# A change to a kernel

A Trainium2 kernel in raw Bass for eight cores. Each change is traced through the code before it is run; then its result is given, and at the end why.

## The inputs

From the reference program:

~~~python
kernel_name = 'mk_prb_d1_jaxref_2048_5a4065'
def setup_inputs(seed: int = 0):
    np.random.seed(seed)
    _w = jnp.asarray
    def _L0_attn_setup():
        import jax, jax.numpy as jnp
        import numpy as np
        NUM_HEADS = 16
        LN_EPS = 1e-05
        def _rope(x):
            S, D = (x.shape[-2], x.shape[-1])
            rot = D // 2
            inv_freq = 1.0 / 10000.0 ** (jnp.arange(0, rot, 2, dtype=jnp.float32) / rot)
            ang = jnp.arange(S, dtype=jnp.float32)[:, None] * inv_freq[None, :]
            ang = jnp.repeat(ang, 2, axis=-1)
            cos, sin = (jnp.cos(ang), jnp.sin(ang))
            xr, xp = (x[..., :rot], x[..., rot:])
            x1, x2 = (xr[..., 0::2], xr[..., 1::2])
            rot_half = jnp.stack((-x2, x1), axis=-1).reshape(xr.shape)
            xr = xr * cos + rot_half * sin
            return jnp.concatenate([xr, xp], axis=-1)
        key = jax.random.key(seed)
        k1, k2, k3 = jax.random.split(key, 3)
        B, S, D = (4, 2048, 2048)
        X = jax.random.normal(k1, (B, S, D), dtype=jnp.float32)
        ln_w = jnp.ones((D,), dtype=jnp.float32)
        ln_b = jnp.zeros((D,), dtype=jnp.float32)
        W_in = jax.random.normal(k2, (D, 3 * D), dtype=jnp.float32) * 0.02
        W_out = jax.random.normal(k3, (D, D), dtype=jnp.float32) * 0.02
        return {'X': X, 'ln_w': ln_w, 'ln_b': ln_b, 'W_in': W_in, 'W_out': W_out}
    _L0_attn_in = _L0_attn_setup()
    def _L0_ffn_setup():
        import jax, jax.numpy as jnp
        import numpy as np
        ZERO_POINT = 128.0
        def _dequant(wq, scale):
            return (wq.astype(jnp.float32) - ZERO_POINT) * scale[:, None]
        key = jax.random.key(seed)
        ks = jax.random.split(key, 7)
        H, I = (2048, 8192)
        B, S = (2, 2048)
        hidden_state = jax.random.normal(ks[0], (B, S, H), dtype=jnp.float32)
        gate_w = jax.random.randint(ks[1], (I, H), 0, 256, dtype=jnp.int32)
        up_w = jax.random.randint(ks[2], (I, H), 0, 256, dtype=jnp.int32)
        down_w = jax.random.randint(ks[3], (H, I), 0, 256, dtype=jnp.int32)
        gate_scale = jax.random.uniform(ks[4], (I,), dtype=jnp.float32) * 0.02
        up_scale = jax.random.uniform(ks[5], (I,), dtype=jnp.float32) * 0.02
        down_scale = jax.random.uniform(ks[6], (H,), dtype=jnp.float32) * 0.02
        return {'hidden_state': hidden_state, 'gate_w': gate_w, 'gate_scale': gate_scale, 'up_w': up_w, 'up_scale': up_scale, 'down_w': down_w, 'down_scale': down_scale}
    _L0_ffn_in = _L0_ffn_setup()
    _d = {
        "L0_attn_X": _L0_attn_in["X"],
        "L0_attn_ln_w": _L0_attn_in["ln_w"],
        "L0_attn_ln_b": _L0_attn_in["ln_b"],
        "L0_attn_W_in": _L0_attn_in["W_in"],
        "L0_attn_W_out": _L0_attn_in["W_out"],
        "L0_ffn_gate_w": _L0_ffn_in["gate_w"],
        "L0_ffn_gate_scale": _L0_ffn_in["gate_scale"],
        "L0_ffn_up_w": _L0_ffn_in["up_w"],
        "L0_ffn_up_scale": _L0_ffn_in["up_scale"],
        "L0_ffn_down_w": _L0_ffn_in["down_w"],
        "L0_ffn_down_scale": _L0_ffn_in["down_scale"],
    }
    _x0 = _d["L0_attn_X"]
    _d["L0_attn_X"] = jax.random.normal(jax.random.fold_in(jax.random.key(seed), 1), (4, 2048, 2048), dtype=_x0.dtype)
    del _x0
    return _d
~~~

## The kernel

This version passes the check below. Parts that the changes do not touch are left out, as marked.

~~~python
import math
from contextlib import ExitStack
import numpy as np
import ml_dtypes
import concourse.bass as bass
import concourse.mybir as mybir
from concourse.bass_utils import run_bass_kernel_spmd
F32 = mybir.dt.float32
BF16 = mybir.dt.bfloat16
AF = mybir.ActivationFunctionType
ALU = mybir.AluOpType
AX = mybir.AxisListType
BF = ml_dtypes.bfloat16
B, S, D, NH, DH, II = 4, 2048, 2048, 16, 128, 8192
ND = D // 128
NT = S // 128
NTO = 8
NI = II // 128
NJ = 64
SCALE = 1.0 / math.sqrt(DH)
EPS = 1e-5
# ... lines 22 to 31 left out
PLACE = [{t: i for i, t in enumerate(ts)} for ts in TILES]
TURNS = [[t for t in ts if t[0][1:] == "R"] for ts in TILES]
DEN_STEP = [5] * 7 + [7]
def plan_of(p):
    work = []
    for i, (kind, t) in enumerate(TILES[p]):
        work += [(0.5 if kind == "V" else 1.0, ("mm", i, c)) for c in range(ND)]
        if kind[1:] == "P":
            work.append((0.0, ("turn", i // 2)))
    total, done, steps = sum(w for w, _ in work), 0.0, [[] for _ in range(64)]
    for w, item in work:
        step = min(63, int(64 * done / total))
        steps[step].append(item)
# ... lines 45 to 49 left out
FILL = [[] for _ in range(64)]
_ORDER = ([(_k, _h) for _k in (0, 1) for _h in range(12)] + [(_k, _h) for _k in (0, 1) for _h in (12, 13)]
          + [(_k, _h) for _k in range(2, 8) for _h in range(14)])
for _i, _item in enumerate(_ORDER):
    FILL[2 + _i * 61 // len(_ORDER)].append(_item)
LATE = [8, 9, 10, 11, 0, 12, 1, 2, 13, 3, 4, 14, 5, 6, 15, 7] + list(range(16, 32))
WHOLE = [sum(_t >= 8 for _t in LATE[:_i + 1]) for _i in range(32)]
BEGUN = [_i + 1 - WHOLE[_i] for _i in range(32)]
PRODUCTS = [(1, 4), (3, 0), (0, 3), (4, 2), (2, 1), (5, 5), (6, 6)]
CASTS = [[[] for _ in range(64)] for _ in range(7)]
for _g in range(7):
    for _q in range(8):
        CASTS[_g][1 + 2 * _q].append(("w", 24 * (_g + 1) + 16 + _q))
        if _g < 6:
            CASTS[_g][17 + 2 * _q].append(("w", 24 * (_g + 2) + _q))
            CASTS[_g][41 + 2 * _q].append(("w", 24 * (_g + 2) + 8 + _q))
    for _q in range(10 if _g < 6 else 4):
        CASTS[_g][44 + 2 * _q].append(("o", 10 * _g + _q))
PARTS = [("w", _n) for _n in range(40)] + [_part for _steps in CASTS for _step in _steps for _part in _step]
RING = {_part: _i for _i, _part in enumerate(PARTS)}
# ... lines 70 to 72 left out
COMING = list(range(13)) + [15, 13, 14]
ORD = [COMING.index(_t) for _t in range(16)]
BY_SCALAR, BY_POOL = [(3, 4), (5, 5), (7, 7), (7, 8)], [(0, 1), (3, 3), (4, 5), (8, 8)]
LAST = [3, 3, 3, 2]
BY_VECTOR = [(1, 3, 5, 7), (0, 1, 3, 5, 7, 9, 11, 13), (1, 4, 7, 10, 13), (1, 4, 7, 10, 13)]
# ... lines 78 to 83 stand in the diff
        d = {}
        def din(name, shape, dtype):
            d[name] = nc.dram_tensor(name, shape, dtype, kind="ExternalInput").ap()
        din("xb", [S, D], F32)
        din("wip", [24, 128, 4096], F32)
# ... lines 89 to 95 stand in the diff
        din("lnbc", [128, ND], F32)
        din("gscp", [128, NI], F32)
        din("uscp", [128, NI], F32)
        din("dsp", [4, 128, 512], F32)
        din("idf", [128, 128], F32)
        d["out"] = nc.dram_tensor("out", [NTO * 128, D], F32, kind="ExternalOutput").ap()
        d["xns"] = nc.dram_tensor("xns", [1024, D], BF16, kind="Internal").ap()
        d["accs"] = nc.dram_tensor("accs", [NTO * 128, D], F32, kind="Internal").ap()
        d["wobs"] = nc.dram_tensor("wobs", [4, 128, 8192], BF16, kind="Internal").ap()
        d["hs"] = nc.dram_tensor("hs", [14, 128, 2048], BF16, kind="Internal").ap()
        d["ctxs"] = nc.dram_tensor("ctxs", [NH, 128, 1024], BF16, kind="Internal").ap()
        self.d = d
        def at(name, shape, dtype, offset):
            return nc.alloc_sbuf_tensor_at(name, shape, dtype, offset=offset)
# ... lines 110 to 114 left out
        self.nmr = at("nmr_sb", [128, NT], F32, c + 2880)
        self.r1p = at("r1p", [128, NT], F32, c + 2944)
# ... lines 117 to 157 left out
        self.xt = [at(f"xt{t}", [128, D], F32, o) for t, o in enumerate(xt_at)]
        self.y = [at(f"y{i}", [128, D], BF16, o) for i, o in enumerate((124672, 202496, 218880, 222976))]
        self.ctxf = at("ctxf", [128, NH * 1024], BF16, a)
        self.early = [at(f"early{i}", [128, 512], F32, a + 32768 + 2048 * i) for i in range(8)]
# ... lines 162 to 168 stand in the diff
        self.su = at("su", [128, 2048], F32, 149248)
# ... lines 170 to 184 stand in the diff
        self.pst = b[2:6]
        self.psc = b[2:4]
        self.pcx = b[4:6]
        self.pm2 = b[6]
        self.pmi = b[7]
        self.po = b[0:4]
        sem = lambda name: st.enter_context(nc.semaphore(name))
# ... lines 192 to 198 left out
        self.s_vself = sem("s_vself")
# ... lines 200 to 241 left out
        self.s_r1p = sem("s_r1p")
# ... lines 243 to 247 left out
        self.s_pr = sem("s_pr")
        self.s_m = sem("s_m")
        self.s_sn = sem("s_sn")
        self.s_c = sem("s_c")
        self.s_f = sem("s_f")
# ... lines 253 to 268 stand in the diff
        return 28 * p + PLACE[p][tile] + 1
    def sync(self, e):
        d = self.d
        self.load_x(e, 0)
        for i, (name, dst) in enumerate([("lnwc", self.lnw), ("lnbc", self.lnb), ("idf", self.idf)]):
            e.dma_start(out=dst[:, :], in_=d[name][:, :]).then_inc(self.s_const[i], 16)
# ... lines 275 to 319 left out
        for i, (name, dst) in enumerate([("gscp", self.gsc), ("uscp", self.usc)]):
            e.dma_start(out=dst[:, :], in_=d[name][:, :]).then_inc(self.s_const[3 + i], 16)
# ... lines 322 to 359 left out
        self.load_job(e, 0)
        e.wait_ge(self.s_bc, 5)
        self.load_job(e, 1)
        e.wait_ge(self.s_po, 16)
        self.load_wob(e, 3)
        for j in range(2, NJ):
# ... lines 366 to 392 stand in the diff
        for q in range(8):
            self.load_wpart(e, 8 * j + q)
    def load_wpart(self, e, n):
        self.load_part(e, ("w", n))
    def load_part(self, e, part):
        i, (kind, n) = RING[part], part
        if i >= 4:
            before = PARTS[i - 4]
            if before[0] == "w":
                e.wait_ge(self.s_wc, before[1] + 1)
            else:
                self.store_part(e, before)
        src = (self.d["wip"][n // 8, :, n % 8 * 512:(n % 8 + 1) * 512] if kind == "w"
               else self.d["wop"][n // 16, :, n % 16 * 512:(n % 16 + 1) * 512])
        e.dma_start(out=self.wf32[i % 4][:, :], in_=src).then_inc(self.s_wl[i % 4], 16)
# ... lines 408 to 412 left out
    def load_turns(self, e, t):
        for name, dst in (("cosp", self.cos), ("sinp", self.sin)):
            e.dma_start(out=dst[:, t * 512:(t + 1) * 512], in_=self.d[name][:, t * 512:(t + 1) * 512]
# ... lines 416 to 432 left out
    def load_rows(self, e, dst, f, t):
        e.dma_start_transpose(out=dst[:, :, :],
                              in_=self.d["xns"][t * 512:(t + 1) * 512, f * 1024:(f + 1) * 1024]
                              ).then_inc(self.s_xl, 16)
    def load_wob(self, e, fg):
        for q in range(2):
            e.wait_ge(self.s_ws[q], 16 * 8 * (fg + 1))
        e.dma_start(out=self.wob[fg][:, :], in_=self.d["wobs"][fg, :, :]).then_inc(self.s_wob[fg], 16)
# ... lines 441 to 456 stand in the diff
        self.out_tensor(e)
        self.gate_tensor(e)
        self.down_tensor(e)
    def first_tensor(self, e):
        e.wait_ge(self.s_const[2], 16)
        e.wait_ge(self.s_bs, 2)
        for _ in range(40):
# ... lines 464 to 643 left out
    def out_tensor(self, e):
# ... lines 645 to 656 left out
        for i in range(4, 32):
# ... lines 658 to 663 left out
            first = 14 if LATE[i] < 8 else 0
            for h in range(first, NH):
                self.outproj(e, i, h, first)
    def outproj(self, e, i, h, first):
        fg, tb = LATE[i] // NTO, LATE[i] % NTO
        m = e.matmul(self.po[i % 4][:, :], self.ctxf[:, h * 1024 + tb * 128:h * 1024 + (tb + 1) * 128],
                     self.wob[fg][:, h * 512:(h + 1) * 512], start=(h == first), stop=(h == NH - 1))
        if h == NH - 1:
            m.then_inc(self.s_po, 1)
    def gate_tensor(self, e):
        e.wait_ge(self.s_bc, 5)
        for j in range(NJ):
            e.wait_ge(self.s_pr, j + 1)
            for i, (w, b) in enumerate(PRODUCTS):
                n = 7 * j + i
                if n >= 8:
                    self.taken_tensor(e, n - 8)
                elif n < 4:
                    e.wait_ge(self.s_poe, WHOLE[28 + n])
                for c in range(8):
                    m = e.matmul(self.bank[n % 8][:, :], self.wc[j % 2][:, w * 1024 + c * 128:w * 1024 + (c + 1) * 128],
                                 self.bc[b][:, c, :], start=(c == 0), stop=(c == 7))
                m.then_inc(self.s_m, 1)
    def taken_tensor(self, e, n):
        j, i = n // 7, n % 7
        if i in (0, 2, 5, 6):
            e.wait_ge(self.s_sn, 4 * j + {0: 1, 2: 2, 5: 3, 6: 4}[i])
# ... lines 691 to 722 stand in the diff
    def vector(self, e):
        for dst, val in ((self.halves, 0.0), (self.ones_f, 1.0), (self.eps_c, EPS),
                         (self.eps2_c, EPS * EPS)):
            e.memset(dst[:, :], val).then_inc(self.s_vconst, 1)
# ... lines 727 to 735 left out
    def first_vector(self, e):
# ... lines 737 to 746 left out
        e.tensor_scalar(self.xt[7][:, :], self.xt[7][:, :], self.ngm[:, 7:8], self.sc[:, 7:8], ALU.add, ALU.mult
# ... lines 748 to 782 left out
    def stats_vector(self, e, t):
# ... lines 784 to 793 left out
        e.tensor_scalar(self.ngm[:, t:t + 1], self.mv[:, t, 0:1], -1.0, None, ALU.mult).then_inc(self.s_ng, 1)
    def odd_vector(self, e, k, cs):
        for c in cs:
            n = 16 * k + c
            e.wait_ge(self.s_tr, n + 1)
            e.tensor_scalar(self.xn2[k][:, c * 512:(c + 1) * 512], self.pst[n % 4][:, :], self.lnw[:, c:c + 1],
                            self.lnb[:, c:c + 1], ALU.mult, ALU.add).then_inc(self.s_td, 1)
    def turn_vector(self, e, p, r):
# ... lines 802 to 812 left out
        dst, size = (self.q2[p % 2], 1024) if kind[0] == "Q" else (self.k2[p % 2], 2048)
# ... lines 814 to 826 left out
    def bound_vector(self, e, p):
# ... lines 828 to 830 left out
        e.wait_ge(self.s_vself, self.nv)
        self.vmark(e.tensor_add(self.qm[:, :], self.qm[:, :], self.km[:, :]))
        e.wait_ge(self.s_vself, self.nv)
# ... lines 834 to 862 left out
    def sum_vector(self, e, u, part):
# ... lines 864 to 874 left out
        if part == 2:
            e.wait_ge(self.s_sm, 3 * u + 3)
            self.vmark(e.tensor_add(t[:, 0:1024], t[:, 0:1024], t[:, 1024:2048]))
            e.wait_ge(self.s_vself, self.nv)
# ... lines 879 to 881 left out
    def scale_vector(self, e, u):
# ... lines 883 to 889 left out
        if g < 7:
            if g >= 2:
                e.wait_ge(self.s_cd[h % 2], 16 * (g - 1))
            dst, o = self.ctx[g % 2], h % 2 * 1024 + qg * 512
        else:
            dst, o = self.ctxf, h * 1024 + qg * 512
        e.tensor_mul(dst[:, o:o + 512], self.pcx[u % 2][:, :], self.rb[:, :]).then_inc(self.s_cx, 1)
    def out_vector(self, e):
# ... lines 898 to 907 left out
        e.tensor_scalar(self.r1p[:, 0:NTO], self.rstd[:, 0:NTO], 1.0, None, ALU.add)
        e.tensor_mul(self.nmr[:, 0:NTO], self.ngm[:, 0:NTO], self.rstd[:, 0:NTO]).then_inc(self.s_r1p, 1)
        e.wait_ge(self.s_po, 24)
        self.prep_first(e, 0)
        self.prep_second(e, 0)
    def rows_of_products(self, e, lo, hi):
        e.wait_ge(self.s_xl, 64)
        x1t, x2u, x1u, x2t = self.bc[0], self.bc[1], self.x1u, self.x2t
        for dst, one, two, op in ((2, x1t, x2u, ALU.add), (3, x1u, x2u, ALU.subtract), (4, x2t, x1t, ALU.subtract),
                                  (5, x1t, x1u, ALU.add), (6, x2t, x2u, ALU.add))[lo:hi]:
            e.tensor_tensor(self.bc[dst][:, :, :], one[:, :, :], two[:, :, :], op).then_inc(self.s_bc, 1)
# ... lines 919 to 934 stand in the diff
        e.tensor_add(wc[:, 2048:4096], wr[:, 0:2048], wc[:, 0:2048])
    def prep_second(self, e, j):
        wr, wc = self.wr[j % 2], self.wc[j % 2]
        e.tensor_add(wc[:, 4096:5120], wc[:, 0:1024], wc[:, 1024:2048])
        e.tensor_tensor(wc[:, 5120:6144], wr[:, 1024:2048], wc[:, 0:1024], ALU.subtract)
        e.tensor_tensor(wc[:, 6144:7168], wr[:, 0:1024], wc[:, 1024:2048], ALU.subtract).then_inc(self.s_pr, 1)
    def gate_vector(self, e):
        for j in range(NJ):
            p = j // 2
# ... lines 944 to 950 stand in the diff
                e.wait_ge(self.s_h, 2 * p if j % 2 else 2 * p - 2)
            e.tensor_add(c2t, b[:, :], self.sd[:, :]).then_inc(self.s_c, 1)
            if j + 1 < NJ:
                self.prep_second(e, j + 1)
            e.wait_ge(self.s_sn, 4 * j + 2)
            e.wait_ge(self.s_m, 7 * j + 4)
            e.tensor_add(c2u, a[:, :], self.scg[:, :]).then_inc(self.s_c, 1)
            e.tensor_add(c1t, a[:, :], self.sd[:, :]).then_inc(self.s_c, 1)
            e.wait_ge(self.s_c, 6 * j + 2)
            e.tensor_tensor(c2u, c2u, b[:, :], ALU.subtract).then_inc(self.s_c, 1)
            e.wait_ge(self.s_m, 7 * j + 5)
# ... lines 962 to 995 stand in the diff
    def scalar(self, e):
        self.first_scalar(e)
        self.attn_scalar(e)
# ... lines 999 to 1056 left out
    def scale_scalar(self, e, t):
        e.wait_ge(self.s_mv, ORD[t] + 1)
        self.amark(e.activation(self.lnv[:, t:t + 1], self.mv[:, t:t + 1, 1], AF.Ln, bias=self.eps2_c[:, :],
                                scale=1.0 + EPS))
        e.wait_ge(self.s_aself, self.na)
        e.activation(self.sc[:, t:t + 1], self.lnv[:, t:t + 1], AF.Exp, scale=-0.5).then_inc(self.s_sc, 1)
    def row_scalar(self, e, t, size):
        e.wait_ge(self.s_sc, ORD[t] + 1)
        e.wait_ge(self.s_ng, ORD[t] + 1)
        self.amark(e.activation(self.nm[:, t:t + 1], self.sc[:, t:t + 1], AF.Identity, scale=self.ngm[:, t:t + 1]))
        e.wait_ge(self.s_aself, self.na)
        e.activation(self.xt[t][:, 0:size], self.xt[t][:, 0:size], AF.Identity, bias=self.nm[:, t:t + 1],
                     scale=self.sc[:, t:t + 1]).then_inc(self.s_xha, 1)
    def dev_scalar(self, e, k):
# ... lines 1071 to 1074 left out
        e.activation(self.rstd[:, lo:hi], self.ln2[:, lo:hi], AF.Exp, scale=-0.5).then_inc(self.s_rs, 1)
    def chunks_scalar(self, e, k, cs):
        for c in cs:
            n = 16 * k + c
            e.wait_ge(self.s_tr, n + 1)
            e.activation(self.xn2[k][:, c * 512:(c + 1) * 512], self.pst[n % 4][:, :], AF.Identity,
                         bias=self.lnb[:, c:c + 1], scale=self.lnw[:, c:c + 1]).then_inc(self.s_te, 1)
    def made_scalar(self, e, kind, t):
        self.evict_scalar(e, 0, PLACE[0][kind, t])
    def evict_scalar(self, e, p, i):
        kind, t = TILES[p][i]
        n = 28 * p + i
        src = self.pj[n % 2]
        e.wait_ge(self.s_pj, n + 1)
        if kind == "V":
            if p >= 2:
                e.wait_ge(self.s_av, 64 * (p - 1))
            e.activation(self.v2[p % 2][:, t * 256:(t + 1) * 256], src[:, 0:256], AF.Copy).then_inc(self.s_ev, 1)
        elif kind[1] == "R":
# ... lines 1094 to 1099 left out
            e.activation(self.rraw[r % 2][:, :], src[:, :], AF.Copy).then_inc(self.s_ev, 1)
        else:
            dst, size = (self.q2[p % 2], 1024) if kind[0] == "Q" else (self.k2[p % 2], 2048)
# ... lines 1103 to 1105 left out
            e.activation(dst[0:64, size + t * 512:size + t * 512 + 512], src[64:128, :], AF.Copy).then_inc(self.s_ev, 1)
    def attn_scalar(self, e):
        for n in range(64 * 8):
# ... lines 1109 to 1117 left out
            e.activation(self.ebig[:, kb * 512:kb * 512 + 512], self.psc[n % 2][:, :], AF.Exp,
                         bias=self.biasc[g % 2][:, hh:hh + 1], scale=SCALE).then_inc(self.s_ex, 1)
# ... lines 1120 to 1123 left out
            else:
                for k, h in FILL[s]:
                    if h == 13:
                        e.wait_ge(self.s_pf, k + 1)
                        e.activation(self.early[k][:, :], self.po[k % 2][:, :], AF.Copy).then_inc(self.s_pp, 1)
    def out_scalar(self, e):
        for i in range(32):
            t, fg = LATE[i] % NTO, LATE[i] // NTO
            dst = self.d["accs"][t * 128:(t + 1) * 128, fg * 512:(fg + 1) * 512]
            if fg == 0:
                e.wait_ge(self.s_poa, BEGUN[i])
                e.dma_start(out=dst, in_=self.early[t][:, :]).then_inc(self.s_ae, 16)
            else:
# ... lines 1137 to 1140 left out
                e.activation(self.xst[n % 8][:, :], self.po[i % 4][:, :], AF.Copy).then_inc(self.s_poe, 1)
                e.wait_ge(self.s_poe, n + 1)
                e.dma_start(out=dst, in_=self.xst[n % 8][:, :]).then_inc(self.s_as[n % 8], 16)
    def gate_scalar(self, e):
# ... lines 1145 to 1149 left out
        for j in range(NJ):
            d, c, f, g = (self.bank[(7 * j + i) % 8] for i in (0, 2, 5, 6))
            if j:
                self.finish_scalar(e, j - 1, 3)
            e.wait_ge(self.s_m, 7 * j + 1)
            if j:
                e.wait_ge(self.s_c, 6 * (j - 1) + 3)
            e.activation(self.sd[:, :], d[:, :], AF.Copy).then_inc(self.s_sn, 1)
            if j:
                self.finish_scalar(e, j - 1, 0)
            e.wait_ge(self.s_m, 7 * j + 3)
            if j:
                e.wait_ge(self.s_ad, 2 * j)
            e.activation(self.scg[:, :], c[:, :], AF.Copy).then_inc(self.s_sn, 1)
            self.finish_scalar(e, j, 2)
            self.finish_scalar(e, j, 1)
            e.wait_ge(self.s_m, 7 * j + 6)
            if j:
                e.wait_ge(self.s_ad, 2 * j - 1)
            e.activation(self.sf[:, :], f[:, :], AF.Copy).then_inc(self.s_sn, 1)
            e.wait_ge(self.s_m, 7 * j + 7)
            e.activation(self.scg[:, :], g[:, :], AF.Copy).then_inc(self.s_sn, 1)
        self.finish_scalar(e, NJ - 1, 3)
        self.finish_scalar(e, NJ - 1, 0)
    def finish_scalar(self, e, j, t):
        p, up = j // 2, j % 2
        dst = (self.su if up else self.sg[p % 2])[:, t * 512:(t + 1) * 512]
        if t in (1, 2):
            e.wait_ge(self.s_c, 6 * j + (5 if t == 1 else 1))
        else:
            e.wait_ge(self.s_ad, 2 * j + (2 if t == 0 else 1))
        scale = (self.usc if up else self.gsc)[:, 2 * p + t // 2:2 * p + t // 2 + 1]
# ... lines 1182 to 1213 stand in the diff
            self.cast_part(e, ("w", q))
        self.row_pool(e, 4, 0)
        self.y_pool(e, 0)
        self.y_pool(e, 1)
# ... lines 1218 to 1255 left out
        for j in range(NJ):
            p = j // 2
            dst = self.su if j % 2 else self.sg[p % 2]
            c1t, c2u = dst[:, 0:512], dst[:, 1536:2048]
# ... lines 1260 to 1265 left out
            if j % 2 == 0:
                continue
            h = self.hres[p] if p < 16 else self.hring[p % 2]
            if p >= 18:
                e.wait_ge(self.s_hd[p % 2], 16 * ((p - 16) // 2))
            for half in (1, 0):
                e.wait_ge(self.s_f, 4 * j + (3 if half else 4))
# ... lines 1273 to 1278 stand in the diff
    def cast_part(self, e, part):
        i, (kind, n) = RING[part], part
        e.wait_ge(self.s_wl[i % 4], 16 * (i // 4 + 1))
        if kind == "o":
# ... lines 1283 to 1290 left out
    def row_pool(self, e, t, first):
        e.wait_ge(self.s_sc, ORD[t] + 1)
        e.wait_ge(self.s_ng, ORD[t] + 1)
        e.tensor_scalar(self.xt[t][:, first:], self.xt[t][:, first:], self.ngm[:, t:t + 1], self.sc[:, t:t + 1],
                        ALU.add, ALU.mult).then_inc(self.s_xhp, 1)
    def y_pool(self, e, n):
# ... lines 1297 to 1307 left out
        e.tensor_scalar(self.y[YBUF[n]][:, :], self.xt[t][:, :], self.rstd[:, t:t + 1], self.sqa[:, t:t + 1],
                        ALU.mult, ALU.mult).then_inc(self.s_y, 1)
# ... lines 1310 to 1330 left out
def host_prep(inputs):
    X = np.asarray(inputs["L0_attn_X"], dtype=np.float32)
    ln_w = np.asarray(inputs["L0_attn_ln_w"], dtype=np.float32)
    ln_b = np.asarray(inputs["L0_attn_ln_b"], dtype=np.float32)
    W_in = np.ascontiguousarray(np.asarray(inputs["L0_attn_W_in"], dtype=np.float32))
    W_out = np.asarray(inputs["L0_attn_W_out"], dtype=np.float32)
    gw = np.asarray(inputs["L0_ffn_gate_w"])
    uw = np.asarray(inputs["L0_ffn_up_w"])
    dw = np.asarray(inputs["L0_ffn_down_w"])
    gs = np.asarray(inputs["L0_ffn_gate_scale"], dtype=np.float32)
    us = np.asarray(inputs["L0_ffn_up_scale"], dtype=np.float32)
    ds = np.asarray(inputs["L0_ffn_down_scale"], dtype=np.float32)
    wip = np.empty((24, 128, 4096), np.float32)
    turned = np.concatenate([np.arange(0, 64), np.arange(128, 192), np.arange(64, 128), np.arange(192, 256)])
    for g in range(8):
        for w, base in enumerate((0, 2048, 4096)):
            blk = W_in[:, base + 2 * g * 128: base + 2 * g * 128 + 256]
            if w < 2:
                blk = blk[:, turned]
            wip[g * 3 + w] = blk.reshape(16, 128, 256).transpose(1, 0, 2).reshape(128, 4096)
    wop = np.empty((4, 128, 8192), np.float32)
    for fg in range(4):
        blk = W_out[:, fg * 512:(fg + 1) * 512]
        wop[fg] = blk.reshape(16, 128, 512).transpose(1, 0, 2).reshape(128, 8192)
    def pack_gu(wq):
        a = wq.astype(np.float32).astype(BF)
        a = a.reshape(32, 2, 128, 2, 8, 128).transpose(0, 5, 1, 3, 4, 2)
        a = np.stack([a[:, :, 0, 1], a[:, :, 1, 0], a[:, :, 0, 0], a[:, :, 1, 1]], axis=2)
        return np.ascontiguousarray(a).reshape(32, 128, 4096)
# ... lines 1360 to 1367 stand in the diff
        lnbc=np.ascontiguousarray(ln_b.reshape(ND, 128).T),
        gscp=np.ascontiguousarray(gs.reshape(NI, 128).T),
        uscp=np.ascontiguousarray(us.reshape(NI, 128).T),
        dsp=np.ascontiguousarray(np.broadcast_to(ds.reshape(4, 1, 512), (4, 128, 512))),
        idf=np.eye(128, dtype=np.float32),
    )
    inv_freq = (1.0 / (10000.0 ** (np.arange(0, 64, 2, dtype=np.float32)
                                   / np.float32(64.0)))).astype(np.float32)
    in_maps = []
    for c in range(8):
        b, qh = c // 2, c % 2
        off = qh * 1024
        pos = (np.arange(S) + off) % S
        ang = pos[:, None].astype(np.float32) * inv_freq[None, :]
        ang2 = np.repeat(ang, 2, axis=1)
        m = dict(shared)
        cos, sin = np.cos(ang2).T.astype(np.float32), np.sin(ang2).T.astype(np.float32)
        m["cosp"] = np.ascontiguousarray(np.concatenate([cos, cos], axis=0))
        sin[0::2] *= -1.0
        m["sinp"] = np.ascontiguousarray(np.concatenate([sin, sin], axis=0))
        m["xb"] = np.ascontiguousarray(np.concatenate([X[b, off:], X[b, :off]], axis=0))
        in_maps.append(m)
    return in_maps
def kernel(**inputs):
    in_maps = host_prep(inputs)
    nc = build_program()
    res = run_bass_kernel_spmd(nc, in_maps, core_ids=list(range(8)))
    Y = np.empty((B, S, D), np.float32)
# ... lines 1396 to 1400 left out
~~~

## The check

Each version is built for the chip and then run in the instruction-level simulator with its race detector on. The run must end, and the outputs must be finite and agree with the reference within bounds. A version can fail by a data race, a semaphore race, a deadlock, NaN or inf, wrong values, a read of memory that it has not written, or a refusal by the build. The simulator fills memory that was never written with NaN and refuses most reads of bytes that still belong to an earlier tile.

## Change 1, to the kernel above

~~~diff
--- before.py
+++ after.py
@@ -78,6 +78,33 @@
 BY_REST = [tuple(_c for _c in range(16) if _c not in _cs) for _cs in BY_VECTOR]
 OUT = [(_n % 16 in BY_VECTOR[_n // 16], sum((_i % 16 in BY_VECTOR[_i // 16]) == (_n % 16 in BY_VECTOR[_n // 16])
                                             for _i in range(_n + 1))) for _n in range(64)]
+GROUPS = [[(0, (2, 3), (1024, 1536, "-")), (4, (3,), (0, 1024, "+"))],
+          [(0, (1, 3), (0,)), (4, (0, 1), (0, 512, "-"))],
+          [(4, (2, 0), (1536,)), (0, (0, 3), (0, 1536, "+"))],
+          [(4, (0,), (512, 1536, "+"))]]
+BLOCKS = [(2, 3), (0, 1, 3), (0, 2, 3), (0,)]
+STEPS = 128
+PAIRS = list(range(16)) + [30, 31] + list(range(16, 30))
+RAW = [(_i, _b) for _i in range(STEPS) for _b in BLOCKS[_i // 16 % 4]]
+RAWS = {_x: _n for _n, _x in enumerate(RAW)}
+MADE = []
+for _i in range(STEPS):
+    _g, _row = _i // 16 % 4, []
+    for _j, _x in enumerate(GROUPS[_g]):
+        if len(_x[2]) == 3:
+            _by_vector = _i < 2 or (_g == 0 and _j == 1) or (_g == 3 and _i % 2 == 0)
+            _row.append((_j, "v" if _by_vector else "p"))
+    MADE.append(_row)
+COUNT = {_e: [sum(_x[1] == _e for _row in MADE[:_i + 1] for _x in _row) for _i in range(STEPS)] for _e in "vp"}
+DONE = []
+DONE_STEP = []
+for _f in range(2):
+    DONE += [(_t, 2 * _f + 1, 4 + _t) for _t in range(4)] + [(_t, 2 * _f, _t) for _t in range(4)]
+    for _t in range(4):
+        DONE += [(4 + _t, 2 * _f, 4 + _t), (4 + _t, 2 * _f + 1, 8 + _t)]
+    DONE_STEP += [64 * _f + _k for _k in (36, 39, 42, 45)]
+    DONE_STEP += ([64 + _k for _k in (3, 4, 5, 6, 7, 7, 8, 8, 9, 9, 10, 10)] if _f == 0 else
+                  [64 + _k for _k in (53, 55, 57, 59)] + [128] * 8)
 class Program:
     def __init__(self, nc, st):
         self.nc = nc
@@ -89,7 +116,7 @@
         din("wop", [4, 128, 8192], F32)
         din("gbp", [32, 128, 4096], BF16)
         din("ubp", [32, 128, 4096], BF16)
-        din("dwp", [32, 128, 4096], BF16)
+        din("dwp", [128, 128, 1024], BF16)
         din("cosp", [128, S], F32)
         din("sinp", [128, S], F32)
         din("lnwc", [128, ND], F32)
@@ -162,7 +189,9 @@
         wob_at = [145152, a + 49152, 87808, 145152]
         self.wob = [at(f"wob{i}", [128, 8192], BF16, o) for i, o in enumerate(wob_at)]
         self.xst = [at(f"xst{i}", [128, 512], F32, (161536, 136960)[i // 4] + 2048 * (i % 4)) for i in range(8)]
-        self.hres = [at(f"hres{i}", [128, 2048], BF16, a + 4096 * i) for i in range(16)]
+        self.hall = [at("hall0", [128, 16, 2048], BF16, a), at("hall1", [128, 2, 2048], BF16, 161536),
+                     at("hall2", [128, 14, 2048], BF16, 169728)]
+        self.hres = [self.hall[0][:, i, :] for i in range(16)]
         self.wc = [at(f"wc{i}", [128, 7168], BF16, 87808 + 14336 * i) for i in range(2)]
         self.wr = [at(f"wr{i}", [128, 4096], BF16, 116480 + 8192 * i) for i in range(2)]
         self.sg = [at(f"sg{i}", [128, 2048], F32, 132864 + 8192 * i) for i in range(2)]
@@ -170,15 +199,19 @@
         self.sd = at("sd", [128, 512], F32, 157440)
         self.scg = at("scg", [128, 512], F32, 159488)
         self.sf = at("sf", [128, 512], F32, 227072)
-        self.hring = [at(f"hring{i}", [128, 2048], BF16, 161536 + 4096 * i) for i in range(2)]
+        self.hring = [self.hall[1][:, i, :] for i in range(2)]
         self.bc = [at(f"bc{i}", [128, 8, 512], BF16, 169728 + 8192 * k) for i, k in enumerate((0, 6, 2, 3, 4, 5, 1))]
         self.x1u = at("x1u", [128, 8, 512], BF16, 104192)
         self.x2t = at("x2t", [128, 8, 512], BF16, 128768)
-        self.hback = [at(f"hback{i}", [128, 2048], BF16, 169728 + 4096 * i) for i in range(14)]
-        self.accl = [at(f"accl{i}", [128, 512], F32, 132864 + 2048 * i) for i in range(8)]
-        self.xl = [at(f"xl{i}", [128, 512], F32, o) for i, o in enumerate((157440, 159488, 227072))]
-        self.dtmp = [at(f"dtmp{i}", [128, 512], F32, 149248 + 2048 * i) for i in range(2)]
-        self.dsc = [at(f"dsc{i}", [128, 512], F32, 153344 + 2048 * i) for i in range(2)]
+        self.hback = [self.hall[2][:, i, :] for i in range(14)]
+        self.raw = [at(f"raw{i}", [128, 1024], BF16, 116480 + 2048 * i) for i in range(8)]
+        self.wd = [[at(f"wd{i}{j}", [128, 1024], BF16, 87808 + 4096 * i + 2048 * j) for j in range(2)] for i in range(2)]
+        self.hd = [[at(f"hd{i}{j}", [128, 2, 512], BF16, o) for j, o in enumerate(os)]
+                   for i, os in enumerate(((96000, 98048), (100096, 157440)))]
+        self.xl = [at(f"xl{i}", [128, 512], F32, 102144 + 2048 * i) for i in range(3)]
+        self.accl = [at(f"accl{i}", [128, 512], F32, 108288 + 2048 * i) for i in range(3)]
+        self.dsc = [at(f"dsc{i}", [128, 512], F32, o) for i, o in enumerate((114432, 159488))]
+        self.sums = [at(f"sums{i}", [128, 512], F32, 132864 + 2048 * i) for i in range(12)]
         self.bank = [nc.alloc_psum_tensor(f"bank{i}", [128, 512], F32) for i in range(8)]
         b = self.bank
         self.pj = b[0:2]
@@ -253,16 +286,23 @@
         self.s_ad = sem("s_ad")
         self.s_h = sem("s_h")
         self.s_hd = [sem(f"s_hd{i}") for i in range(2)]
-        self.s_hb = sem("s_hb")
+        self.s_hb = [sem(f"s_hb{i}") for i in range(7)]
         self.s_ds = [sem(f"s_ds{i}") for i in range(2)]
-        self.s_dk = sem("s_dk")
-        self.s_dt = sem("s_dt")
-        self.s_dv = sem("s_dv")
-        self.s_do = sem("s_do")
+        self.s_lr = [sem(f"s_lr{i}") for i in range(8)]
+        self.s_wd = sem("s_wd")
+        self.s_hv = sem("s_hv")
+        self.s_hp = sem("s_hp")
+        self.s_sp = sem("s_sp")
+        self.s_pg = sem("s_pg")
+        self.s_ed = sem("s_ed")
+        self.s_ea = sem("s_ea")
         self.s_lx = [sem(f"s_lx{i}") for i in range(3)]
+        self.s_la = [sem(f"s_la{i}") for i in range(3)]
         self.s_rx = sem("s_rx")
-        self.s_la = [sem(f"s_la{i}") for i in range(8)]
-        self.s_st = [sem(f"s_st{i}") for i in range(8)]
+        self.s_ra = sem("s_ra")
+        self.s_fm = sem("s_fm")
+        self.s_fn = sem("s_fn")
+        self.s_st = [sem(f"s_st{i}") for i in range(12)]
         self.nv = 0
         self.na = 0
     def evicted(self, p, tile):
@@ -366,27 +406,28 @@
             self.load_job(e, j)
             if j >= 37 and j % 2:
                 self.spill_h(e, (j - 5) // 2)
-        for k in range(3):
-            self.load_job(e, NJ + k)
+        for n in range(8):
+            e.wait_ge(self.s_pr, NJ - 1 if n < 4 else NJ)
+            self.load_raw(e, n)
+        for p in range(28, 30):
+            e.wait_ge(self.s_hd[p % 2], 16 * 7)
+        e.wait_ge(self.s_m, 7 * NJ)
+        for i in range(2):
+            self.load_h(e, i)
         e.wait_ge(self.s_h, 64)
         for q in range(2):
             self.load_ds(e, q)
-        for p in range(28, 30):
-            e.wait_ge(self.s_hd[p % 2], 16 * 7)
-        e.wait_ge(self.s_m, 7 * NJ)
-        for i in range(7):
-            self.load_h(e, i)
-        self.load_job(e, NJ + 3)
-        for i in range(7, 14):
-            self.load_h(e, i)
-        for k in range(4, 32):
-            self.load_job(e, NJ + k)
-            if k in (10, 18):
-                q = k // 8 + 1
-                e.wait_ge(self.s_dv, 8 * (q - 1))
-                self.load_ds(e, q)
-        for r in range(8):
-            e.wait_ge(self.s_st[r], 16 * 4)
+        for n in range(8, len(RAW)):
+            if n % 2 == 0 and n // 2 - 3 < 7:
+                for i in (2 * (n // 2 - 3), 2 * (n // 2 - 3) + 1):
+                    self.load_h(e, i)
+            if RAW[n] == (75, 2):
+                e.wait_ge(self.s_fn, 16)
+                for q in (2, 3):
+                    self.load_ds(e, q)
+            self.load_raw(e, n)
+        for i in range(12):
+            e.wait_ge(self.s_st[i], 16 * (4 if 4 <= i < 8 else 2))
     def load_x(self, e, t):
         e.dma_start(out=self.xt[t][:, :], in_=self.d["xb"][t * 128:(t + 1) * 128, :]).then_inc(self.s_ldx[t], 16)
     def load_w(self, e, j):
@@ -441,16 +482,22 @@
     def load_job(self, e, j):
         if j >= 2:
             e.wait_ge(self.s_pr, j - 1)
-        src = self.d["dwp"][j - NJ, :, :] if j >= NJ else self.d["ubp" if j % 2 else "gbp"][j // 2, :, :]
+        src = self.d["ubp" if j % 2 else "gbp"][j // 2, :, :]
         e.dma_start(out=self.wr[j % 2][:, :], in_=src).then_inc(self.s_lw[j % 2], 16)
     def spill_h(self, e, p):
         if p < 30:
             e.wait_ge(self.s_h, 2 * p + 2)
             e.dma_start(out=self.d["hs"][p - 16, :, :], in_=self.hring[p % 2][:, :]).then_inc(self.s_hd[p % 2], 16)
     def load_h(self, e, i):
-        e.dma_start(out=self.hback[i][:, :], in_=self.d["hs"][i, :, :]).then_inc(self.s_hb, 16)
+        e.dma_start(out=self.hback[i][:, :], in_=self.d["hs"][i, :, :]).then_inc(self.s_hb[i // 2], 16)
     def load_ds(self, e, q):
         e.dma_start(out=self.dsc[q % 2][:, :], in_=self.d["dsp"][q, :, :]).then_inc(self.s_ds[q % 2], 16)
+    def load_raw(self, e, n):
+        i, b = RAW[n]
+        if n >= 8:
+            e.wait_ge(self.s_wd, RAW[n - 8][0] + 1)
+        e.dma_start(out=self.raw[n % 8][:, :], in_=self.d["dwp"][64 * (i // 64) + 16 * b + i % 16, :, :]
+                    ).then_inc(self.s_lr[n % 8], 16)
     def tensor(self, e):
         self.first_tensor(e)
         self.attn_tensor(e)
@@ -691,32 +738,74 @@
         else:
             e.wait_ge(self.s_c, 6 * j + {1: 4, 3: 3, 4: 6}[i])
     def down_tensor(self, e):
-        for k in range(32):
-            q, kk = k // 8, k % 8
-            e.wait_ge(self.s_pr, NJ + k + 1)
-            if k == 0:
-                e.wait_ge(self.s_h, 32)
-            if k == 4:
-                e.wait_ge(self.s_hb, 16 * 14)
-            if k == 7:
+        for i in range(STEPS):
+            f, g, k = i // 64, i // 16 % 4, i % 16
+            e.wait_ge(self.s_wd, i + 1)
+            e.wait_ge(self.s_hv, COUNT["v"][i])
+            if COUNT["p"][i]:
+                e.wait_ge(self.s_hp, COUNT["p"][i])
+            if i == 16:
                 e.wait_ge(self.s_h, 64)
-            for tb in range(8):
-                if kk == 0 and q:
-                    e.wait_ge(self.s_dv, 8 * (q - 1) + tb + 1)
-                elif kk == 0:
-                    self.taken_tensor(e, 7 * NJ - 8 + tb)
-                for i in range(8):
-                    m = e.matmul(self.bank[tb][:, :], self.inner(8 * kk + i, tb),
-                                 self.wc[k % 2][:, i * 512:(i + 1) * 512], start=(kk == 0 and i == 0),
-                                 stop=(kk == 7 and i == 7))
-                if kk == 7:
-                    m.then_inc(self.s_dt, 1)
-                elif tb == 7:
-                    m.then_inc(self.s_dk, 1)
-    def inner(self, block, tb):
-        p, o = block // 2, block % 2 * 1024 + tb * 128
-        rows = self.hres[p] if p < 16 else self.hback[p - 16] if p < 30 else self.hring[p % 2]
-        return rows[:, o:o + 128]
+                for q in range(7):
+                    e.wait_ge(self.s_hb[q], 32)
+            for j, (first, _, rows) in enumerate(GROUPS[g]):
+                for t in range(4):
+                    if k == 0:
+                        self.free_tensor(e, f, g, j, t)
+                    for o in range(2):
+                        src = (self.hd[i % 2][j][:, o, t * 128:(t + 1) * 128] if len(rows) == 3
+                               else self.rows_of(k, rows[0] + t * 128, 128)[:, o, :])
+                        m = e.matmul(self.bank[first + t][:, :], src, self.wd[i % 2][j][:, o * 512:(o + 1) * 512],
+                                     start=(k == 0 and o == 0), stop=(k == 15 and o == 1))
+                    if k == 15:
+                        m.then_inc(self.s_pg, 1)
+            if k < 15:
+                m.then_inc(self.s_sp, 1)
+    def rows_of(self, k, o, size):
+        if k < 8:
+            return self.hall[0][:, 2 * k:2 * k + 2, o:o + size]
+        if k == 8:
+            return self.hall[1][:, :, o:o + size]
+        return self.hall[2][:, 2 * (k - 9):2 * (k - 9) + 2, o:o + size]
+    def free_tensor(self, e, f, g, j, t):
+        if g == 0 and f == 0:
+            self.taken_tensor(e, 7 * NJ - 8 + (t if j == 0 else 4 + t))
+        elif g == 0:
+            e.wait_ge(self.s_ed, 18 + 2 * t if j == 0 else 26 + 2 * t)
+        elif g == 1 and j == 0:
+            e.wait_ge(self.s_ed, 32 * f + t + 1)
+        elif g == 1:
+            e.wait_ge(self.s_ea, 12 * f + t + 1)
+        elif g == 2 and j == 0:
+            e.wait_ge(self.s_ea, 12 * f + 5 + t)
+        elif g == 2:
+            e.wait_ge(self.s_ed, 32 * f + 9 + t)
+        else:
+            e.wait_ge(self.s_ed, 32 * f + 13 + t)
+            e.wait_ge(self.s_ea, 12 * f + 9 + t)
+    def left(self, e, i):
+        if i % 16 == 15:
+            e.wait_ge(self.s_pg, self.products(i // 16 + 1))
+        else:
+            e.wait_ge(self.s_sp, i + 1 - i // 16)
+    def products(self, n):
+        return 28 * (n // 4) + 8 * (n % 4)
+    def sum_rows(self, e, i, engine):
+        k = i % 16
+        for j, by in MADE[i]:
+            if by != engine:
+                continue
+            if i < 2:
+                e.wait_ge(self.s_m, 7 * (NJ - 1))
+            else:
+                self.left(e, i - 2)
+            if i < 16 and k == 8:
+                e.wait_ge(self.s_h, 64)
+            if i < 16 and k > 8:
+                e.wait_ge(self.s_hb[k - 9], 32)
+            one, two, op = GROUPS[i // 16 % 4][j][2]
+            e.tensor_tensor(self.hd[i % 2][j][:, :, :], self.rows_of(k, one, 512), self.rows_of(k, two, 512),
+                            ALU.add if op == "+" else ALU.subtract).then_inc(self.s_hv if engine == "v" else self.s_hp, 1)
     def vmark(self, inst):
         inst.then_inc(self.s_vself, 1)
         self.nv += 1
@@ -919,16 +1008,8 @@
     def prep_first(self, e, j):
         wr, wc = self.wr[j % 2], self.wc[j % 2]
         e.wait_ge(self.s_lw[j % 2], 16 * (j // 2 + 1))
-        if 2 <= j <= NJ + 1:
+        if j >= 2:
             e.wait_ge(self.s_m, 7 * (j - 1))
-        elif j > NJ and (j - NJ) % 8 == 1:
-            e.wait_ge(self.s_dt, j - NJ - 1)
-        elif j > NJ:
-            k = j - NJ - 2
-            e.wait_ge(self.s_dk, k - k // 8 + 1)
-        if j >= NJ:
-            e.tensor_scalar(wc[:, 0:4096], wr[:, :], -128.0, None, ALU.add).then_inc(self.s_pr, 1)
-            return
         self.vmark(e.tensor_scalar(wc[:, 0:2048], wr[:, 2048:4096], -128.0, None, ALU.add))
         self.vmark(e.tensor_scalar(wr[:, 0:2048], wr[:, 0:2048], -128.0, None, ALU.add))
         e.wait_ge(self.s_vself, self.nv)
@@ -944,7 +1025,10 @@
             b, a, x = (self.bank[(7 * j + i) % 8] for i in (1, 3, 4))
             dst = self.su if j % 2 else self.sg[p % 2]
             c1t, c1u, c2t, c2u = (dst[:, 512 * i:512 * i + 512] for i in range(4))
-            self.prep_first(e, j + 1)
+            if j + 1 < NJ:
+                self.prep_first(e, j + 1)
+            else:
+                self.weights_vector(e, 0)
             e.wait_ge(self.s_sn, 4 * j + 1)
             e.wait_ge(self.s_m, 7 * j + 2)
             if p >= 2 - j % 2:
@@ -962,34 +1046,101 @@
             e.tensor_add(c1u, x[:, :], self.scg[:, :]).then_inc(self.s_c, 1)
             e.wait_ge(self.s_c, 6 * j + 3)
             e.tensor_tensor(c1t, c1t, x[:, :], ALU.subtract).then_inc(self.s_c, 1)
+    def weights_vector(self, e, i):
+        if i < 2:
+            e.wait_ge(self.s_m, 7 * (NJ - 1))
+        else:
+            self.left(e, i - 2)
+        group = GROUPS[i // 16 % 4]
+        for j, (_, parts, _) in enumerate(group):
+            for b in parts:
+                n = RAWS[i, b]
+                e.wait_ge(self.s_lr[n % 8], 16 * (n // 8 + 1))
+            raw, dst = [self.raw[RAWS[i, b] % 8] for b in parts], self.wd[i % 2][j]
+            if len(parts) == 1:
+                m = e.tensor_scalar(dst[:, :], raw[0][:, :], -128.0, None, ALU.add)
+            else:
+                m = e.tensor_tensor(dst[:, :], raw[0][:, :], raw[1][:, :], ALU.subtract)
+        m.then_inc(self.s_wd, 1)
+        self.sum_rows(e, i, "v")
     def down_vector(self, e):
-        e.wait_ge(self.s_r1p, 1)
-        for k in range(32):
-            if k < 31:
-                self.prep_first(e, NJ + k + 1)
-            if 1 <= k % 8 <= 4:
-                for tb in (2 * (k % 8) - 2, 2 * (k % 8) - 1):
-                    self.rest_vector(e, 8 * (k // 8) + tb)
-            if k % 8 < 7:
-                continue
-            q = k // 8
-            e.wait_ge(self.s_ds[q % 2], 16 * (q // 2 + 1))
-            for tb in range(8):
-                n = 8 * q + tb
-                e.wait_ge(self.s_dt, n + 1)
-                if n >= 2:
-                    e.wait_ge(self.s_do, n - 1)
-                e.tensor_mul(self.dtmp[n % 2][:, :], self.bank[tb][:, :], self.dsc[q % 2][:, :]).then_inc(self.s_dv, 1)
-                e.wait_ge(self.s_dv, n + 1)
-                e.wait_ge(self.s_rx, n + 1)
-                e.tensor_add(self.accl[tb][:, :], self.accl[tb][:, :], self.dtmp[n % 2][:, :]).then_inc(self.s_do, 1)
-    def rest_vector(self, e, n):
-        tb, x = n % 8, self.xl[n % 3]
-        e.wait_ge(self.s_lx[n % 3], 16 * (n // 3 + 1))
-        self.vmark(e.tensor_scalar(x[:, :], x[:, :], self.r1p[:, tb:tb + 1], self.nmr[:, tb:tb + 1], ALU.mult, ALU.add))
-        e.wait_ge(self.s_la[tb], 16 * (n // 8 + 1))
-        e.wait_ge(self.s_vself, self.nv)
-        e.tensor_add(self.accl[tb][:, :], self.accl[tb][:, :], x[:, :]).then_inc(self.s_rx, 1)
+        e.wait_ge(self.s_h, 64)
+        n = 0
+        for i in range(1, STEPS + 1):
+            g = i // 16 - 1
+            if i % 16 == 1 and i > 16:
+                self.add_first(e, g)
+            if i < STEPS:
+                self.weights_vector(e, i)
+            if i % 16 == 1 and i > 16:
+                self.add_rest(e, g)
+            while n < 32 and DONE_STEP[n] == i < STEPS:
+                self.finish_vector(e, n)
+                n += 1
+        self.add_first(e, 7)
+        while n < 32:
+            if n == 28:
+                self.add_rest(e, 7)
+            self.finish_vector(e, n)
+            n += 1
+    def adds(self, e, dst, one, two, op=ALU.add):
+        e.tensor_tensor(dst[:, :], one[:, :], two[:, :], op).then_inc(self.s_ed, 1)
+    def add_first(self, e, n):
+        f, g = n // 4, n % 4
+        at, b, base = self.sums, self.bank, self.products(n)
+        if g == 0:
+            for t in range(4):
+                if f:
+                    e.wait_ge(self.s_st[t], 16)
+                e.wait_ge(self.s_ea, 12 * f + t + 1)
+                e.wait_ge(self.s_pg, base + t + 1)
+                self.adds(e, at[t], at[4 + t], b[t])
+        elif g == 1:
+            for t in range(4):
+                e.wait_ge(self.s_ea, 12 * f + t + 1)
+                e.wait_ge(self.s_pg, base + t + 1)
+                self.adds(e, at[4 + t], at[4 + t], b[t])
+            for t in range(4):
+                e.wait_ge(self.s_ea, 12 * f + 5 + t)
+                self.adds(e, at[8 + t], at[8 + t], b[t])
+        elif g == 2:
+            for t in range(4):
+                e.wait_ge(self.s_ed, 32 * f + t + 1)
+                e.wait_ge(self.s_pg, base + t + 1)
+                self.adds(e, at[t], at[t], b[4 + t])
+        else:
+            for t in range(2):
+                self.add_last(e, f, t, base)
+    def add_rest(self, e, n):
+        f, g = n // 4, n % 4
+        at, b, base = self.sums, self.bank, self.products(n)
+        if g == 2:
+            for t in range(4):
+                e.wait_ge(self.s_pg, base + 4 + t + 1)
+                e.wait_ge(self.s_ed, 32 * f + 13 + t)
+                self.adds(e, at[t], at[t], b[t])
+                e.wait_ge(self.s_ed, 32 * f + 9 + t)
+                self.adds(e, at[8 + t], at[8 + t], b[t], ALU.subtract)
+        elif g == 3:
+            for t in range(2, 4):
+                self.add_last(e, f, t, base)
+    def add_last(self, e, f, t, base):
+        at, b = self.sums, self.bank
+        e.wait_ge(self.s_pg, base + t + 1)
+        e.wait_ge(self.s_ea, 12 * f + 9 + t)
+        self.adds(e, at[4 + t], at[4 + t], b[4 + t])
+        e.wait_ge(self.s_ed, 32 * f + 18 + 2 * t)
+        self.adds(e, at[8 + t], at[8 + t], b[4 + t])
+    def finish_vector(self, e, n):
+        _, q, slot = DONE[n]
+        f, o, t = n // 16, n % 16, slot % 4
+        dst = self.sums[slot]
+        e.wait_ge(self.s_ds[q % 2], 16 * (f + 1))
+        e.wait_ge(self.s_ed, 32 * f + (5 + t if o < 4 else 17 + 2 * t if o < 8 else 25 + 2 * t if slot < 8 else 26 + 2 * t))
+        e.tensor_mul(dst[:, :], dst[:, :], self.dsc[q % 2][:, :]).then_inc(self.s_fm, 1)
+        e.wait_ge(self.s_ra, n + 1)
+        e.wait_ge(self.s_fm, n + 1)
+        e.tensor_add(dst[:, :], dst[:, :], self.xl[n % 3][:, :]).then_inc(self.s_fn, 1)
     def amark(self, inst):
         inst.then_inc(self.s_aself, 1)
         self.na += 1
@@ -1182,32 +1333,46 @@
         e.activation(dst, dst, AF.Identity if up else AF.Silu, scale=scale).then_inc(self.s_f, 1)
     def down_scalar(self, e):
         e.wait_ge(self.s_h, 64)
-        for tb in range(8):
-            self.load_acc(e, tb)
-        for q in range(4):
-            for n in range(8 * q, 8 * q + 8):
-                self.load_rest(e, n)
-            for n in range(8 * q, 8 * q + 8):
-                self.store_out(e, n)
-            if q < 3:
-                for n in range(8 * q, 8 * q + 8):
-                    e.wait_ge(self.s_st[n % 8], 16 * (q + 1))
-                    self.load_acc(e, n + 8)
+        e.wait_ge(self.s_m, 7 * NJ)
+        e.wait_ge(self.s_r1p, 1)
+        for n in range(3):
+            self.load_rest(e, n)
+        for n in range(2):
+            self.rest_scalar(e, n)
+        for n in range(32):
+            f, o = n // 16, n % 16
+            if o == 0:
+                self.copy_scalar(e, f, 0)
+                self.copy_scalar(e, f, 1)
+            if o == 4:
+                self.copy_scalar(e, f, 2)
+            self.store_out(e, n)
+            if n + 3 < 32:
+                self.load_rest(e, n + 3)
+            if n + 2 < 32:
+                self.rest_scalar(e, n + 2)
+    def copy_scalar(self, e, f, g):
+        for t in range(4):
+            slot, before = (4 + t, 2 * f) if g == 0 else (8 + t, f) if g == 1 else (4 + t, 2 * f + 1)
+            if before:
+                e.wait_ge(self.s_st[slot], 16 * before)
+            e.wait_ge(self.s_pg, self.products(4 * f + g) + (0 if g == 2 else 4) + t + 1)
+            e.activation(self.sums[slot][:, :], self.bank[4 + t][:, :], AF.Copy).then_inc(self.s_ea, 1)
+    def rest_scalar(self, e, n):
+        tb = DONE[n][0]
+        e.wait_ge(self.s_lx[n % 3], 16 * (n // 3 + 1))
+        e.activation(self.xl[n % 3][:, :], self.xl[n % 3][:, :], AF.Identity, bias=self.nmr[:, tb:tb + 1],
+                     scale=self.r1p[:, tb:tb + 1]).then_inc(self.s_rx, 1)
     def load_rest(self, e, n):
-        t, fg = n % 8, n // 8
-        if n >= 3:
-            e.wait_ge(self.s_rx, n - 2)
-        e.dma_start(out=self.xl[n % 3][:, :], in_=self.d["xb"][t * 128:(t + 1) * 128, fg * 512:(fg + 1) * 512]
-                    ).then_inc(self.s_lx[n % 3], 16)
-    def load_acc(self, e, n):
-        t, fg = n % 8, n // 8
-        e.dma_start(out=self.accl[t][:, :], in_=self.d["accs"][t * 128:(t + 1) * 128, fg * 512:(fg + 1) * 512]
-                    ).then_inc(self.s_la[t], 16)
+        tb, q, _ = DONE[n]
+        for name, dst, sem in (("xb", self.xl, self.s_lx), ("accs", self.accl, self.s_la)):
+            e.dma_start(out=dst[n % 3][:, :], in_=self.d[name][tb * 128:(tb + 1) * 128, q * 512:(q + 1) * 512]
+                        ).then_inc(sem[n % 3], 16)
     def store_out(self, e, n):
-        t, fg = n % 8, n // 8
-        e.wait_ge(self.s_do, n + 1)
-        e.dma_start(out=self.d["out"][t * 128:(t + 1) * 128, fg * 512:(fg + 1) * 512], in_=self.accl[t][:, :]
-                    ).then_inc(self.s_st[t], 16)
+        tb, q, slot = DONE[n]
+        e.wait_ge(self.s_fn, n + 1)
+        e.dma_start(out=self.d["out"][tb * 128:(tb + 1) * 128, q * 512:(q + 1) * 512], in_=self.sums[slot][:, :]
+                    ).then_inc(self.s_st[slot], 16)
     def gpsimd(self, e):
         self.row_pool(e, 3, 1024)
         for q in range(4):
@@ -1273,6 +1438,15 @@
                 o = half * 1024
                 e.tensor_mul(h[:, o:o + 1024], self.sg[p % 2][:, o:o + 1024], self.su[:, o:o + 1024]
                              ).then_inc(self.s_h, 1)
+        n = 0
+        for i in range(STEPS + 1):
+            if i < STEPS:
+                self.sum_rows(e, i, "p")
+            while n < 32 and DONE_STEP[n] <= min(i + 3, STEPS):
+                e.wait_ge(self.s_rx, n + 1)
+                e.wait_ge(self.s_la[n % 3], 16 * (n // 3 + 1))
+                e.tensor_add(self.xl[n % 3][:, :], self.xl[n % 3][:, :], self.accl[n % 3][:, :]).then_inc(self.s_ra, 1)
+                n += 1
     def cast_pool(self, e, j):
         for q in range(8):
             self.cast_part(e, ("w", 8 * j + q))
@@ -1360,8 +1534,8 @@
     gbp = pack_gu(gw)
     ubp = pack_gu(uw)
     a = dw.astype(np.float32).astype(BF)
-    a = a.reshape(4, 512, 8, 8, 128)
-    dwp = np.ascontiguousarray(a.transpose(0, 2, 4, 3, 1)).reshape(32, 128, 4096)
+    a = a.reshape(2, 2, 512, 32, 2, 128)[:, :, :, PAIRS].reshape(2, 2, 512, 16, 2, 2, 128)
+    dwp = np.ascontiguousarray(a.transpose(0, 5, 1, 3, 6, 4, 2)).reshape(128, 128, 1024)
     shared = dict(
         wip=wip, wop=wop, gbp=gbp, ubp=ubp, dwp=dwp,
         lnwc=np.ascontiguousarray(ln_w.reshape(ND, 128).T),
~~~

### Trace

1. The hunks in diff order, without judgement.
 - Tables: GROUPS, BLOCKS, STEPS = 128, RAW, MADE, COUNT, DONE and DONE_STEP.
 - Input dwp becomes [128, 128, 1024].
 - SBUF: hall0-2 with views hres, hring and hback; new raw, wd, hd, xl, accl, dsc and sums.
 - Semaphores: s_hb is split into 7; new s_lr, s_wd, s_hv, s_hp, s_sp, s_pg, s_ed, s_ea, s_la, s_ra, s_fm, s_fn and s_st.
 - Sync queue: raw, h and ds loads.
 - Tensor: down_tensor over 128 steps on banks 0-7.
 - Vector: prep_first loses its down branch; weights_vector, add_* and finish_vector are new.
 - Scalar: copy_scalar, rest_scalar and stores.
 - Pool: row sums and the xl + accl sums.
 - Host: dwp packing.

2. Space. wd takes 87808..96000. hd takes 96000..102144 plus 157440..159488. xl takes 102144..108288, accl 108288..114432, and dsc 114432..116480 plus 159488..161536. raw takes 116480..132864 and sums 132864..157440. hall1 takes 161536..169728 and hall2 169728..227072. These tile the old wc, wr, sg, su, sd, scg, hring and bc areas with no overlap among the new names.

3. Can raw overwrite live wr? Slots 0-3 lie in wr[0], whose last reader is prep_second(62); the load waits `s_pr` 63. Slots 4-7 lie in wr[1] and wait 64. With one `s_pr` increment per job, both are closed.

4. Can wd and hd overwrite live wc? Step 0 runs inside gate_vector at j = 63 and waits `7 * (NJ - 1)` = 441, so job 62 has left wc[0], which holds all of wd and hd except hd[1][1]. Job 63 reads wc[1], at 102144 and above. hd[1][1] lies on sd, but step 1 follows the vector wait on `s_h` 64. Loads into xl and accl wait for both `s_h` 64 and `s_m` 448. Closed.

5. h reloads. Spills cover p = 16..29, seven per semaphore, and both are waited at 112. bc is free at `s_m` 448. load_h(0) and load_h(1) come first, then pairs at n = 8, 10, ..., 18 bring i = 2..13. Each `s_hb[q]` reaches 32, its full two-DMA total, which is the complete count the Trainium skill's DMA page asks for. Step 9 needs pair 0 and step 15 pair 6, queued before n = 18 (step 9). No cycle.

6. Tensor counters. `s_sp` rises 15 times per 16 steps: left(17) wants 18 - 1 = 17, which is 15 + 2. `s_pg` rises 8, 8, 8, 4 per pass, so products(7) = 28 + 24 = 52 and the last group gives 53..56. Each bank has one start at k = 0, o = 0 and one stop at k = 15, o = 1.

7. Does the raw load at (75, 2) stall? It waits `s_fn` 16. DONE_STEP[14] and DONE_STEP[15] are 74, so the vector engine finishes them after weights_vector(74), before it needs step 75. It closes if the pool engine delivers `s_ra` 16 in time.

8. Pool look-ahead, first pass. After sum_rows(i) the pool handles every n with `DONE_STEP[n] <= min(i + 3, STEPS)`. It waits `s_rx` n + 1. Scalar issues rest_scalar(0) and rest_scalar(1) up front, and rest_scalar(n + 2) only after store_out(n), which waits `s_fn` n + 1. So pool item n needs finish_vector(n - 2). At i = 71 item 15 needs finish 13, done at vector step 73. That step needs left(71), and tensor step 71 needs pool sums only through 71, already issued. The margin is exactly enough. Items 0-3, at i = 33, 36, 39 and 42, need at most finish 1, at step 39; fine.

9. Second pass, middle. DONE_STEP[16..23] = 100, 103, 106, 109, 117, 119, 121, 123. Item 23 is taken at i = 120 and needs finish 21, at step 119. Fine. Before that, copy_scalar(1, 0) waits for two stores of slots 4-7, both issued in the first pass.

10. Second pass, end. DONE_STEP[24..31] are all 128. At i = 124 the bound is 127, so nothing is taken. At i = 125 the bound is min(128, 128) = 128 and the loop tries all of 24..31 before i = 126.
 - Item 24 needs rest_scalar(24), issued after store_out(22); finish 22 is at step 121.
 - Item 25 needs store_out(23); finish 23 is at step 123.
 - Item 26 waits `s_rx` 27. rest_scalar(26) stands in scalar's n = 24 trip, after store_out(24), which waits `s_fn` 25.

11. When does finish_vector(24) run? In the loop the condition is `DONE_STEP[n] == i < STEPS`. With 128 it is false even at i = 128. It therefore runs after `self.add_first(7)`, whose add_last waits `s_pg` 53. That value comes only from tensor step 127, at k = 15.

12. Does step 127 need the pool? GROUPS[3] holds one three-part row, (512, 1536, "+"). `_by_vector` is `_i < 2`, or g = 0 with j = 1, or g = 3 with even i. For i = 127 all are false, so MADE[127] = [(0, "p")]. Tensor waits `s_hp` COUNT["p"][127], which includes the sum that only the pool's trip i = 127 makes. Step 125 was made before the pool's inner loop, and 126 belongs to vector, so 127 is the missing one.

13. The cycle: pool at i = 125, item 26, waits on scalar's rest 26; scalar waits in store_out(24) on finish 24; vector waits in add_first(7) on `s_pg` 53; tensor waits at step 127 on `s_hp`; that increment sits behind item 26 on the pool queue. Could another line raise `s_rx`? Only rest_scalar does, 26 times by then. The Trainium skill's PSUM page calls the ScalarE, VectorE and GpSimd queues strict FIFO, so the later sum cannot pass the waiting instruction.

14. Remaining places, briefly. The finish waits match `s_ed`: 32 per pass, with slots t final at 5 + t for slot 4 + t of group 1, and at 17 + 2t, 25 + 2t and 26 + 2t later. The bf16 row and weight sums read SBUF only, so pool touches no PSUM. Sums slots wait for their stores before reuse. The total semaphore count cannot be formed from the printed lines.

15. Forecast: the hand-over into the new buffers appears ordered and no earlier fault was found. The five-party wait near step 125 arises on every schedule, since it rests on program order and counts alone. The run should stop with the last outputs unwritten.

Verdict before the run: it deadlocks (chance of passing: 3 in 100).

### Result

The version failed with a data race.

~~~text
PsumBankConflict: PSUM bank conflict (core 0): DVE READ(bank4) and the earlier Activation READ(bank4) both use PSUM bank 4, partitions 0-31, and nothing orders them: the earlier instruction is Activation instruction #1585 and engine DVE is only synchronized with Activation instructions through #1576.
Prior Instruction I-23682 : ACT Activation out=[dt.float32@sums4_196_set:[[512, 128], [1, 512]]] in=[dt.float32@bank4_set:[[512, 128], [1, 512]], 0, 1, 0] func=ActivationFunctionType.Copy  update:S[s_ea]++1
Current Instruction I-18830 : DVE TensorTensor out=[dt.float32@sums0_192_set:[[512, 128], [1, 512]]] in=[dt.float32@sums0_192_set:[[512, 128], [1, 512]], dt.float32@bank4_set:[[512, 128], [1, 512]]] op=AluOpType.add  update:S[s_ed]++1
~~~

## Trying a fix

The message names Activation #1585, copying `bank4` into `sums4` (`s_ea`), and a DVE add of `bank4` into `sums0` (`s_ed`); DVE is synchronized only through Activation #1576. That add is `add_first`'s g == 2 branch. It and `copy_scalar(e, f, 2)` both start on `s_pg` `base + t + 1`, and neither waits for the other; change 1 added both readers. Different bytes or two reads do not excuse one bank and quadrant. The three copies of a pass raise `s_ea` to 4, 8 and 12, so DVE needs `12 * f + 9 + t` before its add. `free_tensor` already demands that count before group 3, so this side adds no new dependency direction. No other bank has two unordered readers. Separately, steps 10 to 13 found a real cycle: pool must make sum 127 before items 24 to 31.

~~~diff
--- before.py
+++ after.py
@@ -1108,4 +1108,5 @@
                 e.wait_ge(self.s_ed, 32 * f + t + 1)
                 e.wait_ge(self.s_pg, base + t + 1)
+                e.wait_ge(self.s_ea, 12 * f + 9 + t)
                 self.adds(e, at[t], at[t], b[4 + t])
         else:
@@ -1443,5 +1444,5 @@
             if i < STEPS:
                 self.sum_rows(e, i, "p")
-            while n < 32 and DONE_STEP[n] <= min(i + 3, STEPS):
+            while n < 32 and DONE_STEP[n] <= min(i + 3, STEPS - (i < STEPS)):
                 e.wait_ge(self.s_rx, n + 1)
                 e.wait_ge(self.s_la[n % 3], 16 * (n // 3 + 1))
~~~

All four banks gain an order between the copy and the add, in both passes. The copies follow `store_out(3)` and `store_out(19)`, whose finishes stand at steps 45 and 109, before the adds at 49 and 113, so the wait closes no cycle. The pool bound stays 127 until i = 128, so sum 127 precedes the last eight items. What remains is a hidden fault in left-out lines or in the new buffers, which weighs less than the evidence. Chance of passing: 84 in 100.

The patched version passed the check.

The run confirms that the two hunks together pass; neither was tested alone, and no chip ran them. The wait cures the conflict and gives up the copy and add of one bank at once; Pool's early items 24 and 25 go too. "No other bank has two unordered readers" holds only for banks other than 4 to 7: banks 5 to 7 had them as bank 4 did, and the patch covers them. "items 24 to 31" is too wide: sum 127 had to precede item 26.

## Why change 1 failed

The deciding rule is in the Trainium skill's PSUM page: two engines on one bank and quadrant must be ordered, reads included. Before the change only VectorE read the banks in the down phase; ScalarE issued DMAs there.

A chip would be at risk too: that page measured overlapping ScalarE and VectorE reads of one bank and quadrant raising `PSUM_COLLISION`, mostly with wrong data. Here both wait for the same `s_pg` value, so the two can overlap (not run).

The trace in hindsight. No step set `copy_scalar` beside `add_first`. Step 6 counted matmuls and `s_pg`, and step 14 checked `s_ed` values and that Pool stays off PSUM, but neither listed the readers of each bank; step 15 then said no earlier fault was found. The printed clue was in `free_tensor`: before group 3 reuses banks 4-7 it waits for both `s_ed` 32f + 13 + t and `s_ea` 12f + 9 + t, so two engines read the same banks.

The cycle of steps 10 to 13 holds on recount, but no run showed it: the conflict stands at vector steps 49 and 113, before it. The patched version does not have it, since `min(i + 3, STEPS - (i < STEPS))` is at most 127 until Pool's last trip, so the last eight items follow every sum. Step 15's error was ranking the cycle as met first. Its "five-party" is also a miscount: the cycle of step 13 runs through four engines, Pool, ScalarE, VectorE and TensorE. Step 1 lists `xl`, `accl`, `dsc`, `s_la` and `s_st` as new, but the change only moved or resized them; nothing later turns on that.

To carry over. When a change splits the evacuation of PSUM banks between ScalarE and VectorE, list every reader of each bank per group and look for a wait between the engines; a shared wait on the producing matmul orders neither against the other, and reads by two engines conflict when they touch one bank in the same 32-partition quadrant and nothing orders them.
